# A change to a kernel

A Trainium2 kernel in raw Bass. Each change is traced through the code before it is run; then its result is given, and at the end why.

## The inputs

From the reference program:

~~~python
kernel_name = 'mk_cond_seq_d1_seqx_r4_5a38b0'
_drawn_inputs = setup_inputs
def setup_inputs(seed: int=0):
    np.random.seed(seed)
    _w = jnp.asarray
    def _rec_inputs():
        import jax
        import jax.numpy as jnp
        _rk = jax.random.key(seed)
        x = -0.0003929 + 0.9999 * jax.random.normal(jax.random.fold_in(_rk, 1), (16, 256, 256), jnp.float32)
        _lenS = 256 - jax.random.randint(jax.random.fold_in(_rk, 7), (16,), 0, max(1, 256 // 4) + 1, jnp.int32)
        _lenS2 = 256 - jax.random.randint(jax.random.fold_in(_rk, 8), (16,), 0, max(1, 256 // 4) + 1, jnp.int32)
        cond_256 = -0.0209273 + 1.04763 * jax.random.normal(jax.random.fold_in(_rk, 11), (16, 64), jnp.float32)
        return (x, cond_256)
    x, cond_256 = _rec_inputs()
    def _L0_cond_setup():
        import jax, jax.numpy as jnp
        import numpy as np
        EPS = 1e-06
        def act_quant(x):
            scale = 127.0 / jnp.clip(jnp.max(jnp.abs(x), axis=-1, keepdims=True), 1e-05, None)
            return jnp.clip(jnp.round(x * scale), -128.0, 127.0) / scale
        def weight_quant(w):
            scale = 1.0 / jnp.clip(jnp.mean(jnp.abs(w)), 1e-05, None)
            return jnp.clip(jnp.round(w * scale), -1.0, 1.0) / scale
        key = jax.random.key(seed)
        k0, k1, k2, k3, k4 = jax.random.split(key, 5)
        B, S, D, FF, C = (4, 1024, 256, 1024, 64)
        return {'x': jax.random.normal(k0, (B, S, D), jnp.float32), 'cond': jax.random.normal(k1, (B, C), jnp.float32), 'norm_w': jax.random.normal(k2, (D, C), jnp.float32) * 0.02, 'up_w': jax.random.normal(k3, (2 * FF, D), jnp.float32) * 0.02, 'down_w': jax.random.normal(k4, (D, FF), jnp.float32) * 0.02}
    _L0_cond_all = _L0_cond_setup()
    _L0_cond_in = {k: v for k, v in _L0_cond_all.items() if k in ('norm_w', 'up_w', 'down_w')}
    del _L0_cond_all
    return {'x': x, 'cond_256': cond_256, 'L0_cond_norm_w': _L0_cond_in['norm_w'], 'L0_cond_up_w': _L0_cond_in['up_w'], 'L0_cond_down_w': _L0_cond_in['down_w']}
def setup_inputs(seed=0):
    import zlib
    import numpy as np
    out = dict(_drawn_inputs(seed))
    spreads = {}
    factors = {'cond_256': 8.0, 'L0_cond_norm_w': 8.0}
    for name, (base, spread) in spreads.items():
        noise = np.random.default_rng([zlib.crc32(name.encode()), seed]).standard_normal(out[name].shape)
        drawn = base * np.exp(spread * noise) if base else spread * noise
        out[name] = jnp.asarray(drawn.astype(out[name].dtype))
    for name, factor in factors.items():
        out[name] = (out[name] * factor).astype(out[name].dtype)
    return out
~~~

## The kernel

This version passes the check below.

~~~python
from contextlib import ExitStack
import concourse.bass as bass
from concourse import mybir
P = 128
F32 = mybir.dt.float32
F32R = mybir.dt.float32r
FP16 = mybir.dt.float16
BF16 = mybir.dt.bfloat16
I32 = mybir.dt.int32
ALU = mybir.AluOpType
ACT = mybir.ActivationFunctionType
AX = mybir.AxisListType
EPS = 1e-6
CLIP = 1e-5
QMAX = 127.0
ROUND = 1.5 * 2.0 ** 23
FP16_BIAS = 1536.0
ROUND_FP16 = ROUND + 0x6600
RSQRT_SEED = float(0x5F3759DF)
RSQRT_STEPS = 4
def gated_ffn(nc, x_rows, x_cols, cond_t, norm_t, up_t, down_t, out_rows):
    bodies, _, K, body_tokens = x_cols.shape
    batches, _, per_batch, D = x_rows.shape
    C = cond_t.shape[0]
    UP_BLOCKS, BLOCK = up_t.shape[1], up_t.shape[3]
    HALVES = UP_BLOCKS // 2
    FF = HALVES * BLOCK
    FCH = FF // P
    TILES = body_tokens // P
    ROWS = TILES // per_batch
    TOK = per_batch * P
    assert K * P == D and FCH * P == FF and bodies * ROWS == batches
    with ExitStack() as ctx:
        def sb(name, shape, dt):
            return ctx.enter_context(nc.sbuf_tensor(name, shape, dt))
        def psum(name, shape, dt):
            return ctx.enter_context(nc.psum_tensor(name, shape, dt))
        def sem(name):
            return ctx.enter_context(nc.semaphore(name))
        x_sb = sb("x_sb", [P, batches, per_batch, D], F32)
        xt_sb = sb("xt_sb", [P, bodies, K, body_tokens], F32)
        up_sb = sb("up_sb", [P, UP_BLOCKS, K, BLOCK], F32)
        down_sb = sb("down_sb", [P, FCH, D], F32)
        cond_sb = sb("cond_sb", [C, batches], F32)
        norm_sb = sb("norm_sb", [C, K, P], F32)
        up_hi = sb("up_hi", [P, UP_BLOCKS, K, BLOCK], F32R)
        up_lo = sb("up_lo", [P, UP_BLOCKS, K, BLOCK], F32R)
        xs_hi = sb("xs_hi", [P, ROWS, K, TOK], F32R)
        xs_lo = sb("xs_lo", [P, ROWS, K, TOK], F32R)
        down_round = sb("down_round", [P, FCH, D], F32)
        down_abs = sb("down_abs", [P, FCH, D], F32)
        down_q = sb("down_q", [P, FCH, D], BF16)
        h_q = sb("h_q", [P, 2, FCH, P], BF16)
        gelu = sb("gelu", [P, HALVES, BLOCK], F32)
        h = sb("h", [P, 2, FF], F32)
        h_round = sb("h_round", [P, 2, FF], F32)
        ident = sb("ident", [P, P], FP16)
        ones = sb("ones", [P, P], F32)
        round_bias = sb("round_bias", [P, 1], F32)
        scale_sb = sb("scale_sb", [P, K, batches], F32)
        square = sb("square", [P, TILES, D], F32)
        sumsq = sb("sumsq", [P, TILES], F32)
        ms = sb("ms", [P, TILES], F32)
        rs = sb("rs", [P, TILES], F32)
        rs_next = sb("rs_next", [P, TILES], F32)
        newton = sb("newton", [P, TILES], F32)
        absmax = sb("absmax", [P, HALVES], F32)
        rowmax = sb("rowmax", [P, 1], F32)
        clipped = sb("clipped", [P, 1], F32)
        inverse = sb("inverse", [P, 1], F32)
        quant = sb("quant", [P, 2], F32)
        dequant = sb("dequant", [P, 2], F32)
        down_sum = sb("down_sum", [P, 1], F32)
        down_mean = sb("down_mean", [P, 1], F32)
        down_scale = sb("down_scale", [P, 1], F32)
        down_factor = sb("down_factor", [P, 1], F32)
        gate_ps = [psum(f"gate_ps{c}", [P, BLOCK], F32) for c in range(HALVES)]
        val_ps = [psum(f"val_ps{c}", [P, BLOCK], F32) for c in range(HALVES)]
        turn_ps = [psum(f"turn_ps{n}", [P, FF], FP16) for n in range(2)]
        y_ps = [psum(f"y_ps{n}", [P, 512], F32) for n in range(2)]
        cond_loaded = sem("cond_loaded")
        up_loaded = [sem(f"up_loaded{n}") for n in range(UP_BLOCKS)]
        down_loaded = sem("down_loaded")
        xt_loaded = sem("xt_loaded")
        x_loaded = sem("x_loaded")
        stored = sem("stored")
        ident_zero = sem("ident_zero")
        ident_ready = sem("ident_ready")
        ones_ready = sem("ones_ready")
        bias_ready = sem("bias_ready")
        scale_ps_ready = sem("scale_ps_ready")
        scale_ready = sem("scale_ready")
        up_hi_ready = sem("up_hi_ready")
        up_lo_ready = sem("up_lo_ready")
        down_sum_ready = sem("down_sum_ready")
        down_sum_ps_ready = sem("down_sum_ps_ready")
        down_step = sem("down_step")
        down_q_ready = sem("down_q_ready")
        sumsq_ready = sem("sumsq_ready")
        newton_step = sem("newton_step")
        ms_ready = sem("ms_ready")
        rs_next_ready = sem("rs_next_ready")
        rs_ready = sem("rs_ready")
        xs_hi_ready = sem("xs_hi_ready")
        xs_ready = sem("xs_ready")
        gate_ready = sem("gate_ready")
        val_ready = sem("val_ready")
        gelu_ready = sem("gelu_ready")
        h_ready = sem("h_ready")
        absmax_ready = sem("absmax_ready")
        rowmax_ready = sem("rowmax_ready")
        clipped_ready = sem("clipped_ready")
        inverse_ready = sem("inverse_ready")
        quant_ready = sem("quant_ready")
        dequant_ready = sem("dequant_ready")
        round_ready = sem("round_ready")
        turned = sem("turned")
        h_q_ready = sem("h_q_ready")
        y_ready = sem("y_ready")
        y_done = sem("y_done")
        block = ctx.enter_context(nc.Block())
        @block.sync
        def _(sp):
            sp.dma_start(cond_sb[:, :], cond_t).then_inc(cond_loaded, 16)
            sp.dma_start(norm_sb[:, :, :], norm_t).then_inc(cond_loaded, 16)
            sp.dma_start(xt_sb[:, 0, :, :], x_cols[0]).then_inc(xt_loaded, 16)
            for n in range(UP_BLOCKS):
                sp.dma_start(up_sb[:, n, :, :], up_t[:, n, :, :]).then_inc(up_loaded[n], 16)
                if n == 0:
                    sp.dma_start(x_sb[:, 0:ROWS, :, :], x_rows[0:ROWS].rearrange("b p j d -> p b j d"))\
                        .then_inc(x_loaded, 16)
            sp.dma_start(down_sb[:, :, :], down_t).then_inc(down_loaded, 16)
            with sp.Fori(1, bodies) as i:
                sp.wait_ge(xt_loaded, 16 * i)
                sp.dma_start(xt_sb[:, bass.ds(i, 1), :, :].rearrange("p o k t -> p (o k t)"),
                             x_cols[bass.ds(i, 1)].rearrange("o p k t -> p (o k t)"))\
                    .then_inc(xt_loaded, 16)
                sp.wait_ge(x_loaded, 16 * i)
                sp.dma_start(x_sb[:, bass.ds(i * ROWS, ROWS), :, :],
                             x_rows[bass.ds(i * ROWS, ROWS)].rearrange("b p j d -> p b j d"))\
                    .then_inc(x_loaded, 16)
            with sp.Fori(0, batches) as b:
                sp.wait_ge(y_done, (b + 1) * per_batch)
                sp.dma_start(out_rows[bass.ds(b, 1)].rearrange("o p j d -> (o p) (j d)"),
                             x_sb[:, bass.ds(b, 1), :, :].rearrange("p o j d -> p (o j d)")).then_inc(stored, 16)
            sp.wait_ge(stored, 16 * batches)
        @block.gpsimd
        def _(pool):
            nc.gpsimd.memset(ones[:, :], 1.0).then_inc(ones_ready, 1)
            nc.gpsimd.memset(round_bias[:, :], ROUND_FP16).then_inc(bias_ready, 1)
            nc.gpsimd.memset(ident[:, :], 0.0).then_inc(ident_zero, 1)
            pool.wait_ge(ident_zero, 1)
            nc.gpsimd.affine_select(out=ident[:, :], in_=ident[:, :], compare_op=ALU.not_equal, fill=1.0,
                                    base=0, pattern=[[-1, P]], channel_multiplier=1).then_inc(ident_ready, 1)
        @block.tensor
        def _(pe):
            def parts(b_slot, j):
                tokens = slice((j % per_batch) * P, (j % per_batch + 1) * P)
                for k in range(K):
                    yield k, xs_hi[:, b_slot, k, tokens], up_hi
                    yield k, xs_hi[:, b_slot, k, tokens], up_lo
                    yield k, xs_lo[:, b_slot, k, tokens], up_hi
            def up_product(out, j, n, done):
                every = list(parts(j // per_batch, j))
                for m, (k, x_part, up_part) in enumerate(every):
                    mm = nc.tensor.matmul(out[:, :], x_part, up_part[:, n, k, :],
                                          start=(m == 0), stop=(m == len(every) - 1))
                mm.then_inc(done, 1)
            def gate_half(i, j, c, first):
                t = i * TILES + j
                if first and j == 0:
                    pe.wait_ge(up_hi_ready, 2 * c + 1)
                    pe.wait_ge(up_lo_ready, 2 * c + 1)
                else:
                    pe.wait_ge(gelu_ready, HALVES * (t - 1) + c + 1)
                up_product(gate_ps[c], j, 2 * c, gate_ready)
            def val_half(i, j, c, first):
                t = i * TILES + j
                if first and j == 0:
                    pe.wait_ge(up_hi_ready, 2 * c + 2)
                    pe.wait_ge(up_lo_ready, 2 * c + 2)
                else:
                    pe.wait_ge(h_ready, HALVES * (t - 1) + c + 1)
                up_product(val_ps[c], j, 2 * c + 1, val_ready)
            def turn(t, slot, reused):
                pe.wait_ge(round_ready, t + 1)
                if reused:
                    pe.wait_ge(h_q_ready, t - 1)
                low = h_round[:, slot, :].bitcast(FP16).rearrange("p (f two) -> p f two", two=2)[:, :, 0]
                for n in range(FCH):
                    mm = nc.tensor.transpose(turn_ps[slot][:, n * P:(n + 1) * P],
                                             low[:, n * P:(n + 1) * P], ident[:, :])
                mm.then_inc(turned, 1)
            def down_product(t, slot, reused):
                pe.wait_ge(h_q_ready, t + 1)
                if reused:
                    pe.wait_ge(y_done, t - 1)
                for n in range(FCH):
                    mm = nc.tensor.matmul(y_ps[slot][:, 0:D], h_q[:, slot, n, :], down_q[:, n, :],
                                          start=(n == 0), stop=(n == FCH - 1))
                mm.then_inc(y_ready, 1)
            def body(i, first):
                for j in range(TILES):
                    t = i * TILES + j
                    if j % per_batch == 0:
                        pe.wait_ge(xs_ready, i * ROWS + j // per_batch + 1)
                    gate_half(i, j, 0, first)
                    val_half(i, j, 0, first)
                    gate_half(i, j, 1, first)
                    if not (first and j == 0):
                        turn(t - 1, (j - 1) % 2, not (first and j < 3))
                    val_half(i, j, 1, first)
                    if not (first and j == 0):
                        down_product(t - 1, (j - 1) % 2, not (first and j < 3))
            pe.wait_ge(cond_loaded, 32)
            for k in range(K):
                mm = nc.tensor.matmul(y_ps[1][:, k * batches:(k + 1) * batches], norm_sb[:, k, :], cond_sb[:, :],
                                      start=True, stop=True)
            mm.then_inc(scale_ps_ready, 1)
            pe.wait_ge(ones_ready, 1)
            pe.wait_ge(ident_ready, 1)
            pe.wait_ge(down_sum_ready, 1)
            nc.tensor.matmul(y_ps[0][:, 0:1], ones[:, :], down_sum[:, :], start=True, stop=True)\
                .then_inc(down_sum_ps_ready, 1)
            body(0, True)
            with pe.Fori(1, bodies) as i:
                body(i, False)
            last = bodies * TILES - 1
            turn(last, last % 2, True)
            down_product(last, last % 2, True)
        @block.scalar
        def _(act):
            def sum_of_squares(i, j):
                row = x_sb[:, bass.ds(i * ROWS + j // per_batch, 1), j % per_batch, :]\
                    .rearrange("p o d -> p (o d)")
                nc.scalar.activation(square[:, j, :], row, ACT.Square,
                                     accum_out=sumsq[:, j:j + 1]).then_inc(sumsq_ready, 1)
            def gelu_half(i, j, c, first):
                t = i * TILES + j
                act.wait_ge(gate_ready, HALVES * t + c + 1)
                if j == 0 and c == 0:
                    act.wait_ge(rs_ready, i + 1)
                if not (first and j == 0):
                    act.wait_ge(h_ready, HALVES * (t - 1) + c + 1)
                nc.scalar.activation(gelu[:, c, :], gate_ps[c][:, :], ACT.Gelu,
                                     scale=rs[:, j:j + 1]).then_inc(gelu_ready, 1)
            def round_rows(t, slot, reused):
                act.wait_ge(quant_ready, t + 1)
                if reused:
                    act.wait_ge(turned, t - 1)
                nc.scalar.activation(h_round[:, slot, :], h[:, slot, :], ACT.Identity,
                                     scale=quant[:, slot:slot + 1], bias=round_bias[:, :])\
                    .then_inc(round_ready, 1)
            def body(i, first, last):
                for j in range(TILES):
                    t = i * TILES + j
                    if j == 0 and not last:
                        act.wait_ge(x_loaded, 16 * (i + 2))
                        act.wait_ge(ms_ready, i + 1)
                    gelu_half(i, j, 0, first)
                    if not (first and j == 0):
                        round_rows(t - 1, (j - 1) % 2, not (first and j < 3))
                    if not last:
                        sum_of_squares(i + 1, j)
                    gelu_half(i, j, 1, first)
            act.wait_ge(x_loaded, 16)
            for j in range(TILES):
                sum_of_squares(0, j)
            for n in range(UP_BLOCKS):
                act.wait_ge(up_loaded[n], 16)
                nc.scalar.activation(up_hi[:, n, :, :], up_sb[:, n, :, :], ACT.Copy).then_inc(up_hi_ready, 1)
            act.wait_ge(down_loaded, 16)
            nc.scalar.activation(down_abs[:, :, :], down_sb[:, :, :], ACT.Abs, accum_out=down_sum[:, :])\
                .then_inc(down_sum_ready, 1)
            act.wait_ge(bias_ready, 1)
            body(0, True, False)
            with act.Fori(1, bodies - 1) as i:
                body(i, False, False)
            body(bodies - 1, False, True)
            last = bodies * TILES - 1
            round_rows(last, last % 2, True)
        @block.vector
        def _(dve):
            def rsqrt(i):
                v, y = ms[:, :], rs_next[:, :]
                steps = 3 * RSQRT_STEPS
                dve.wait_ge(sumsq_ready, (i + 1) * TILES)
                nc.vector.tensor_scalar(v, sumsq[:, :], 1.0 / D, EPS, ALU.mult, ALU.add)\
                    .then_inc(ms_ready, 1)
                dve.wait_ge(ms_ready, i + 1)
                nc.vector.tensor_scalar(y.bitcast(I32), v.bitcast(I32), -0.5, RSQRT_SEED, ALU.mult, ALU.add)\
                    .then_inc(newton_step, 1)
                for n in range(RSQRT_STEPS):
                    dve.wait_ge(newton_step, i * steps + 3 * n + 1)
                    nc.vector.scalar_tensor_tensor(newton[:, :], y, -0.5, y, ALU.mult, ALU.mult)\
                        .then_inc(newton_step, 1)
                    dve.wait_ge(newton_step, i * steps + 3 * n + 2)
                    nc.vector.tensor_tensor(newton[:, :], newton[:, :], v, ALU.mult).then_inc(newton_step, 1)
                    dve.wait_ge(newton_step, i * steps + 3 * n + 3)
                    ins = nc.vector.scalar_tensor_tensor(y, newton[:, :], 1.5, y, ALU.add, ALU.mult)
                    if n < RSQRT_STEPS - 1:
                        ins.then_inc(newton_step, 1)
                    else:
                        ins.then_inc(rs_next_ready, 1)
            def next_rsqrt(i, reused):
                if reused:
                    dve.wait_ge(quant_ready, i * TILES)
                dve.wait_ge(rs_next_ready, i + 1)
                nc.vector.tensor_copy(rs[:, :], rs_next[:, :]).then_inc(rs_ready, 1)
            def scaled_parts(i, row, reused):
                b = i * ROWS + row
                if row == 0:
                    dve.wait_ge(xt_loaded, 16 * (i + 1))
                if reused:
                    dve.wait_ge(val_ready, (b - ROWS + 1) * per_batch * HALVES)
                tokens = slice(row * TOK, (row + 1) * TOK)
                for k in range(K):
                    xt = xt_sb[:, bass.ds(i, 1), k, tokens].rearrange("p o t -> p (o t)")
                    nc.vector.tensor_scalar(xs_hi[:, row, k, :], xt, scale_sb[:, k, bass.ds(b, 1)], None, ALU.mult)\
                        .then_inc(xs_hi_ready, 1)
                for k in range(K):
                    xt = xt_sb[:, bass.ds(i, 1), k, tokens].rearrange("p o t -> p (o t)")
                    dve.wait_ge(xs_hi_ready, b * K + k + 1)
                    ins = nc.vector.scalar_tensor_tensor(xs_lo[:, row, k, :], xt, scale_sb[:, k, bass.ds(b, 1)],
                                                         xs_hi[:, row, k, :].bitcast(F32), ALU.mult, ALU.subtract)
                ins.then_inc(xs_ready, 1)
            def h_half(i, j, c, first):
                t = i * TILES + j
                slot = j % 2
                columns = slice(c * BLOCK, (c + 1) * BLOCK)
                dve.wait_ge(val_ready, HALVES * t + c + 1)
                dve.wait_ge(gelu_ready, HALVES * t + c + 1)
                if c == 0 and not (first and j < 2):
                    dve.wait_ge(round_ready, t - 1)
                nc.vector.tensor_tensor(h[:, slot, columns], val_ps[c][:, :], gelu[:, c, :], ALU.mult)\
                    .then_inc(h_ready, 1)
                dve.wait_ge(h_ready, HALVES * t + c + 1)
                nc.vector.tensor_reduce(absmax[:, c:c + 1], h[:, slot, columns], AX.X, ALU.max,
                                        apply_absolute_value=True).then_inc(absmax_ready, 1)
            def row_factors(i, j):
                t = i * TILES + j
                slot = j % 2
                r = rs[:, j:j + 1]
                dve.wait_ge(absmax_ready, HALVES * (t + 1))
                nc.vector.tensor_scalar(rowmax[:, :], absmax[:, 0:1], absmax[:, 1:2], r, ALU.max, ALU.mult)\
                    .then_inc(rowmax_ready, 1)
                dve.wait_ge(rowmax_ready, t + 1)
                nc.vector.tensor_scalar(clipped[:, :], rowmax[:, :], CLIP, None, ALU.max).then_inc(clipped_ready, 1)
                dve.wait_ge(clipped_ready, t + 1)
                nc.vector.reciprocal(inverse[:, :], clipped[:, :]).then_inc(inverse_ready, 1)
                dve.wait_ge(inverse_ready, t + 1)
                nc.vector.tensor_scalar(quant[:, slot:slot + 1], inverse[:, :], r, QMAX, ALU.mult, ALU.mult)\
                    .then_inc(quant_ready, 1)
                nc.vector.tensor_scalar(dequant[:, slot:slot + 1], clipped[:, :], down_factor[:, :], None,
                                        ALU.mult).then_inc(dequant_ready, 1)
            def integers(t, slot, reused):
                dve.wait_ge(turned, t + 1)
                if reused:
                    dve.wait_ge(y_ready, t - 1)
                nc.vector.tensor_scalar(h_q[:, slot, :, :].rearrange("p n t -> p (n t)"), turn_ps[slot][:, :],
                                        -FP16_BIAS, None, ALU.add).then_inc(h_q_ready, 1)
            def result(i, j):
                t = i * TILES + j
                row = x_sb[:, bass.ds(i * ROWS + j // per_batch, 1), j % per_batch, :]\
                    .rearrange("p o d -> p (o d)")
                dve.wait_ge(y_ready, t + 1)
                dve.wait_ge(dequant_ready, t + 1)
                nc.vector.scalar_tensor_tensor(row, y_ps[j % 2][:, 0:D], dequant[:, j % 2:j % 2 + 1], row,
                                               ALU.mult, ALU.add).then_inc(y_done, 1)
            def before(i, j):
                return (i, j - 1) if j else (i - 1, TILES - 1)
            def body(i, first, last):
                for j in range(TILES):
                    t = i * TILES + j
                    h_half(i, j, 0, first)
                    if j == 0:
                        scaled_parts(i, 1, not first)
                    if j == per_batch and not last:
                        scaled_parts(i + 1, 0, True)
                    if not (first and j == 0):
                        integers(t - 1, (j - 1) % 2, not (first and j < 3))
                    if first and j == 0:
                        down_weights()
                    if j == TILES - 1 and not last:
                        rsqrt(i + 1)
                    h_half(i, j, 1, first)
                    row_factors(i, j)
                    if j == TILES - 1 and not last:
                        next_rsqrt(i + 1, True)
                    if not (first and j == 0):
                        result(*before(i, j))
            def down_weights():
                dve.wait_ge(down_sum_ps_ready, 1)
                nc.vector.tensor_scalar(down_mean[:, :], y_ps[0][:, 0:1], 1.0 / (FF * D), CLIP, ALU.mult, ALU.max)\
                    .then_inc(down_step, 1)
                dve.wait_ge(down_step, 1)
                nc.vector.tensor_scalar(down_factor[:, :], down_mean[:, :], 1.0 / QMAX, None, ALU.mult)\
                    .then_inc(down_step, 1)
                nc.vector.reciprocal(down_scale[:, :], down_mean[:, :]).then_inc(down_step, 1)
                dve.wait_ge(down_step, 3)
                dve.wait_ge(down_sum_ready, 1)
                nc.vector.tensor_scalar(down_round[:, :, :], down_sb[:, :, :], down_scale[:, :], 1.0,
                                        ALU.mult, ALU.min).then_inc(down_step, 1)
                dve.wait_ge(down_step, 4)
                nc.vector.tensor_scalar(down_round[:, :, :], down_round[:, :, :], -1.0, ROUND,
                                        ALU.max, ALU.add).then_inc(down_step, 1)
                dve.wait_ge(down_step, 5)
                nc.vector.tensor_scalar(down_q[:, :, :], down_round[:, :, :], -ROUND, None, ALU.add)\
                    .then_inc(down_q_ready, 1)
            dve.wait_ge(scale_ps_ready, 1)
            nc.vector.tensor_scalar(scale_sb[:, :, :].rearrange("p k b -> p (k b)"), y_ps[1][:, 0:K * batches],
                                    1.0, None, ALU.add).then_inc(scale_ready, 1)
            dve.wait_ge(scale_ready, 1)
            scaled_parts(0, 0, False)
            for n in range(UP_BLOCKS):
                dve.wait_ge(up_hi_ready, n + 1)
                nc.vector.tensor_tensor(up_lo[:, n, :, :], up_sb[:, n, :, :], up_hi[:, n, :, :].bitcast(F32),
                                        ALU.subtract).then_inc(up_lo_ready, 1)
                if n == 0:
                    rsqrt(0)
                    next_rsqrt(0, False)
            body(0, True, False)
            with dve.Fori(1, bodies - 1) as i:
                body(i, False, False)
            body(bodies - 1, False, True)
            last = bodies * TILES - 1
            integers(last, last % 2, True)
            result(bodies - 1, TILES - 1)
def kernel(x, cond_256, L0_cond_norm_w, L0_cond_up_w, L0_cond_down_w):
    import numpy as np
    import concourse.bacc as bacc
    from concourse.bass_utils import run_bass_kernel_spmd
    x, cond, norm_w, up_w, down_w = (np.asarray(a) for a in (x, cond_256, L0_cond_norm_w, L0_cond_up_w,
                                                             L0_cond_down_w))
    batches, seq, d = x.shape
    ff = down_w.shape[1]
    per_batch, k, half, body_rows = seq // P, d // P, ff // 2, 2
    x_rows = x.reshape(batches, P, per_batch, d)
    x_cols = x_rows.reshape(batches // body_rows, body_rows, P, per_batch, k, P).transpose(0, 5, 4, 1, 3, 2)
    x_cols = x_cols.reshape(batches // body_rows, P, k, body_rows * seq)
    up_t = up_w.reshape(2, 2, half, k, P)[::-1].transpose(4, 1, 0, 3, 2).reshape(P, 4, k, half)
    down_t = down_w.reshape(d, ff // P, P).transpose(2, 1, 0)
    norm_t = norm_w.reshape(k, P, -1).transpose(2, 0, 1)
    arrays = {"x_rows": x_rows, "x_cols": x_cols, "cond_t": cond.T, "norm_t": norm_t, "up_t": up_t,
              "down_t": down_t}
    arrays = {name: np.ascontiguousarray(a) for name, a in arrays.items()}
    nc = bacc.Bacc("TRN2", target_bir_lowering=False, num_devices=1)
    args = [nc.dram_tensor(name, a.shape, mybir.dt.from_np(a.dtype), kind="ExternalInput").ap()
            for name, a in arrays.items()]
    out = nc.dram_tensor("y_rows", x_rows.shape, F32, kind="ExternalOutput").ap()
    gated_ffn(nc, *args, out)
    r = run_bass_kernel_spmd(nc, [arrays], core_ids=[0])
    return r.results[0]["y_rows"].reshape(batches, seq, d)
~~~

## The check

Each version is built for the chip and then run in the instruction-level simulator with its race detector on. The run must end, and the outputs must be finite and agree with the reference within bounds. A version can fail by a data race, a semaphore race, a deadlock, NaN or inf, wrong values, a read of memory that it has not written, or a refusal by the build. The simulator fills memory that was never written with NaN and refuses most reads of bytes that still belong to an earlier tile.

## Change 1, to the kernel above

~~~diff
--- before.py
+++ after.py
@@ -4,7 +4,6 @@
 P = 128
 F32 = mybir.dt.float32
 F32R = mybir.dt.float32r
-FP16 = mybir.dt.float16
 BF16 = mybir.dt.bfloat16
 I32 = mybir.dt.int32
 ALU = mybir.AluOpType
@@ -14,8 +13,6 @@
 CLIP = 1e-5
 QMAX = 127.0
 ROUND = 1.5 * 2.0 ** 23
-FP16_BIAS = 1536.0
-ROUND_FP16 = ROUND + 0x6600
 RSQRT_SEED = float(0x5F3759DF)
 RSQRT_STEPS = 4
 def gated_ffn(nc, x_rows, x_cols, cond_t, norm_t, up_t, down_t, out_rows):
@@ -52,21 +49,21 @@
         down_q = sb("down_q", [P, FCH, D], BF16)
         h_q = sb("h_q", [P, 2, FCH, P], BF16)
         gelu = sb("gelu", [P, HALVES, BLOCK], F32)
-        h = sb("h", [P, 2, FF], F32)
+        h = sb("h", [P, 2, FF + 1], F32)
         h_round = sb("h_round", [P, 2, FF], F32)
-        ident = sb("ident", [P, P], FP16)
+        h_int = sb("h_int", [P, 2, FF], BF16)
+        scale_sb = sb("scale_sb", [P, K, batches], F32)
         ones = sb("ones", [P, P], F32)
         round_bias = sb("round_bias", [P, 1], F32)
-        scale_sb = sb("scale_sb", [P, K, batches], F32)
         square = sb("square", [P, TILES, D], F32)
         sumsq = sb("sumsq", [P, TILES], F32)
         ms = sb("ms", [P, TILES], F32)
         rs = sb("rs", [P, TILES], F32)
+        rs_quant = sb("rs_quant", [P, TILES], F32)
         rs_next = sb("rs_next", [P, TILES], F32)
         newton = sb("newton", [P, TILES], F32)
-        absmax = sb("absmax", [P, HALVES], F32)
-        rowmax = sb("rowmax", [P, 1], F32)
-        clipped = sb("clipped", [P, 1], F32)
+        absmax = sb("absmax", [P, 1], F32)
+        rowmax = sb("rowmax", [P, 2], F32)
         inverse = sb("inverse", [P, 1], F32)
         quant = sb("quant", [P, 2], F32)
         dequant = sb("dequant", [P, 2], F32)
@@ -76,7 +73,7 @@
         down_factor = sb("down_factor", [P, 1], F32)
         gate_ps = [psum(f"gate_ps{c}", [P, BLOCK], F32) for c in range(HALVES)]
         val_ps = [psum(f"val_ps{c}", [P, BLOCK], F32) for c in range(HALVES)]
-        turn_ps = [psum(f"turn_ps{n}", [P, FF], FP16) for n in range(2)]
+        setup_ps = psum("setup_ps", [P, 512], F32)
         y_ps = [psum(f"y_ps{n}", [P, 512], F32) for n in range(2)]
         cond_loaded = sem("cond_loaded")
         up_loaded = [sem(f"up_loaded{n}") for n in range(UP_BLOCKS)]
@@ -84,8 +81,8 @@
         xt_loaded = sem("xt_loaded")
         x_loaded = sem("x_loaded")
         stored = sem("stored")
-        ident_zero = sem("ident_zero")
-        ident_ready = sem("ident_ready")
+        sp_passed = sem("sp_passed")
+        pool_passed = sem("pool_passed")
         ones_ready = sem("ones_ready")
         bias_ready = sem("bias_ready")
         scale_ps_ready = sem("scale_ps_ready")
@@ -99,7 +96,6 @@
         sumsq_ready = sem("sumsq_ready")
         newton_step = sem("newton_step")
         ms_ready = sem("ms_ready")
-        rs_next_ready = sem("rs_next_ready")
         rs_ready = sem("rs_ready")
         xs_hi_ready = sem("xs_hi_ready")
         xs_ready = sem("xs_ready")
@@ -109,49 +105,103 @@
         h_ready = sem("h_ready")
         absmax_ready = sem("absmax_ready")
         rowmax_ready = sem("rowmax_ready")
-        clipped_ready = sem("clipped_ready")
         inverse_ready = sem("inverse_ready")
         quant_ready = sem("quant_ready")
         dequant_ready = sem("dequant_ready")
         round_ready = sem("round_ready")
-        turned = sem("turned")
-        h_q_ready = sem("h_q_ready")
+        h_int_ready = sem("h_int_ready")
+        turned = [sem(f"turned{n}") for n in range(2)]
         y_ready = sem("y_ready")
         y_done = sem("y_done")
         block = ctx.enter_context(nc.Block())
+        def wait_alone(engine, semaphore, value, passed):
+            engine.wait_ge(semaphore, value)
+            engine.sem_inc(passed, 1)
+        def of_slot(i, j):
+            return i * (TILES // 2) + j // 2
+        def before(i, j):
+            return (i, j - 1) if j >= 1 else (i - 1, j - 1 + TILES)
+        def two_before(i, j):
+            return before(*before(i, j))
         @block.sync
         def _(sp):
-            sp.dma_start(cond_sb[:, :], cond_t).then_inc(cond_loaded, 16)
-            sp.dma_start(norm_sb[:, :, :], norm_t).then_inc(cond_loaded, 16)
-            sp.dma_start(xt_sb[:, 0, :, :], x_cols[0]).then_inc(xt_loaded, 16)
-            for n in range(UP_BLOCKS):
-                sp.dma_start(up_sb[:, n, :, :], up_t[:, n, :, :]).then_inc(up_loaded[n], 16)
-                if n == 0:
-                    sp.dma_start(x_sb[:, 0:ROWS, :, :], x_rows[0:ROWS].rearrange("b p j d -> p b j d"))\
-                        .then_inc(x_loaded, 16)
-            sp.dma_start(down_sb[:, :, :], down_t).then_inc(down_loaded, 16)
-            with sp.Fori(1, bodies) as i:
-                sp.wait_ge(xt_loaded, 16 * i)
+            def load_body(i):
                 sp.dma_start(xt_sb[:, bass.ds(i, 1), :, :].rearrange("p o k t -> p (o k t)"),
                              x_cols[bass.ds(i, 1)].rearrange("o p k t -> p (o k t)"))\
                     .then_inc(xt_loaded, 16)
-                sp.wait_ge(x_loaded, 16 * i)
                 sp.dma_start(x_sb[:, bass.ds(i * ROWS, ROWS), :, :],
                              x_rows[bass.ds(i * ROWS, ROWS)].rearrange("b p j d -> p b j d"))\
                     .then_inc(x_loaded, 16)
-            with sp.Fori(0, batches) as b:
+            def store_row(b):
                 sp.wait_ge(y_done, (b + 1) * per_batch)
                 sp.dma_start(out_rows[bass.ds(b, 1)].rearrange("o p j d -> (o p) (j d)"),
                              x_sb[:, bass.ds(b, 1), :, :].rearrange("p o j d -> p (o j d)")).then_inc(stored, 16)
+            def turn(t, slot, reused):
+                if reused:
+                    wait_alone(sp, y_ready, t - 1, sp_passed)
+                wait_alone(sp, h_int_ready, t + 1, sp_passed)
+                sp.dma_start_transpose(h_q[:, slot, :, :], h_int[:, slot, :]).then_inc(turned[slot], 16)
+            def body(i, first, last):
+                if not last:
+                    sp.wait_ge(xt_loaded, 16 * (i + 1))
+                    sp.wait_ge(x_loaded, 16 * (i + 1))
+                    load_body(i + 1)
+                for j in range(TILES):
+                    turn(i * TILES + j, j % 2, not (first and j < 2))
+                    if j % per_batch == 1 and not (first and j == 1):
+                        store_row(i * ROWS + j // per_batch - 1)
+            sp.dma_start(cond_sb[:, :], cond_t).then_inc(cond_loaded, 16)
+            sp.dma_start(norm_sb[:, :, :], norm_t).then_inc(cond_loaded, 16)
+            sp.dma_start(up_sb[:, 0, :, :], up_t[:, 0, :, :]).then_inc(up_loaded[0], 16)
+            load_body(0)
+            for n in range(1, UP_BLOCKS):
+                sp.dma_start(up_sb[:, n, :, :], up_t[:, n, :, :]).then_inc(up_loaded[n], 16)
+            sp.dma_start(down_sb[:, :, :], down_t).then_inc(down_loaded, 16)
+            body(0, True, False)
+            with sp.Fori(1, bodies - 1) as i:
+                body(i, False, False)
+            body(bodies - 1, False, True)
+            store_row(batches - 1)
             sp.wait_ge(stored, 16 * batches)
         @block.gpsimd
         def _(pool):
+            def rsqrt(i):
+                v, y = ms[:, :], rs_next[:, :]
+                steps = 1 + 4 * RSQRT_STEPS
+                pool_wait(sumsq_ready, (i + 1) * TILES)
+                nc.gpsimd.tensor_scalar(v, sumsq[:, :], 1.0 / D, EPS, ALU.mult, ALU.add).then_inc(ms_ready, 1)
+                pool_wait(ms_ready, i + 1)
+                nc.gpsimd.tensor_scalar(y.bitcast(I32), v.bitcast(I32), -0.5, RSQRT_SEED, ALU.mult, ALU.add)\
+                    .then_inc(newton_step, 1)
+                for n in range(RSQRT_STEPS):
+                    at = i * steps + 4 * n
+                    pool_wait(newton_step, at + 1)
+                    nc.gpsimd.tensor_tensor(newton[:, :], y, y, ALU.mult).then_inc(newton_step, 1)
+                    pool_wait(newton_step, at + 2)
+                    nc.gpsimd.tensor_tensor(newton[:, :], newton[:, :], v, ALU.mult).then_inc(newton_step, 1)
+                    pool_wait(newton_step, at + 3)
+                    nc.gpsimd.tensor_scalar(newton[:, :], newton[:, :], -0.5, 1.5, ALU.mult, ALU.add)\
+                        .then_inc(newton_step, 1)
+                    pool_wait(newton_step, at + 4)
+                    nc.gpsimd.tensor_tensor(y, newton[:, :], y, ALU.mult).then_inc(newton_step, 1)
+                pool_wait(newton_step, (i + 1) * steps)
+            def use_rs(tiles):
+                nc.gpsimd.tensor_scalar(rs_quant[:, tiles], rs_next[:, tiles], QMAX, None, ALU.mult)\
+                    .then_inc(rs_ready, 1)
+                nc.gpsimd.tensor_copy(rs[:, tiles], rs_next[:, tiles]).then_inc(rs_ready, 1)
+            def pool_wait(semaphore, value):
+                wait_alone(pool, semaphore, value, pool_passed)
             nc.gpsimd.memset(ones[:, :], 1.0).then_inc(ones_ready, 1)
-            nc.gpsimd.memset(round_bias[:, :], ROUND_FP16).then_inc(bias_ready, 1)
-            nc.gpsimd.memset(ident[:, :], 0.0).then_inc(ident_zero, 1)
-            pool.wait_ge(ident_zero, 1)
-            nc.gpsimd.affine_select(out=ident[:, :], in_=ident[:, :], compare_op=ALU.not_equal, fill=1.0,
-                                    base=0, pattern=[[-1, P]], channel_multiplier=1).then_inc(ident_ready, 1)
+            nc.gpsimd.memset(round_bias[:, :], ROUND).then_inc(bias_ready, 1)
+            rsqrt(0)
+            use_rs(slice(0, TILES - 1))
+            use_rs(slice(TILES - 1, TILES))
+            with pool.Fori(1, bodies) as i:
+                rsqrt(i)
+                pool_wait(quant_ready, i * TILES - 1)
+                use_rs(slice(0, TILES - 1))
+                pool_wait(quant_ready, i * TILES)
+                use_rs(slice(TILES - 1, TILES))
         @block.tensor
         def _(pe):
             def parts(b_slot, j):
@@ -182,17 +232,9 @@
                 else:
                     pe.wait_ge(h_ready, HALVES * (t - 1) + c + 1)
                 up_product(val_ps[c], j, 2 * c + 1, val_ready)
-            def turn(t, slot, reused):
-                pe.wait_ge(round_ready, t + 1)
-                if reused:
-                    pe.wait_ge(h_q_ready, t - 1)
-                low = h_round[:, slot, :].bitcast(FP16).rearrange("p (f two) -> p f two", two=2)[:, :, 0]
-                for n in range(FCH):
-                    mm = nc.tensor.transpose(turn_ps[slot][:, n * P:(n + 1) * P],
-                                             low[:, n * P:(n + 1) * P], ident[:, :])
-                mm.then_inc(turned, 1)
-            def down_product(t, slot, reused):
-                pe.wait_ge(h_q_ready, t + 1)
+            def down_product(i, j, reused):
+                t, slot = i * TILES + j, j % 2
+                pe.wait_ge(turned[slot], 16 * (of_slot(i, j) + 1))
                 if reused:
                     pe.wait_ge(y_done, t - 1)
                 for n in range(FCH):
@@ -206,28 +248,27 @@
                         pe.wait_ge(xs_ready, i * ROWS + j // per_batch + 1)
                     gate_half(i, j, 0, first)
                     val_half(i, j, 0, first)
+                    if first and j == 1:
+                        pe.wait_ge(ones_ready, 1)
+                        pe.wait_ge(down_sum_ready, 1)
+                        nc.tensor.matmul(setup_ps[:, 0:1], ones[:, :], down_sum[:, :], start=True, stop=True)\
+                            .then_inc(down_sum_ps_ready, 1)
+                    if not (first and j < 2):
+                        if first and j == 2:
+                            pe.wait_ge(down_q_ready, 1)
+                        down_product(*two_before(i, j), not (first and j < 4))
                     gate_half(i, j, 1, first)
-                    if not (first and j == 0):
-                        turn(t - 1, (j - 1) % 2, not (first and j < 3))
                     val_half(i, j, 1, first)
-                    if not (first and j == 0):
-                        down_product(t - 1, (j - 1) % 2, not (first and j < 3))
             pe.wait_ge(cond_loaded, 32)
             for k in range(K):
-                mm = nc.tensor.matmul(y_ps[1][:, k * batches:(k + 1) * batches], norm_sb[:, k, :], cond_sb[:, :],
+                mm = nc.tensor.matmul(setup_ps[:, k * batches:(k + 1) * batches], norm_sb[:, k, :], cond_sb[:, :],
                                       start=True, stop=True)
             mm.then_inc(scale_ps_ready, 1)
-            pe.wait_ge(ones_ready, 1)
-            pe.wait_ge(ident_ready, 1)
-            pe.wait_ge(down_sum_ready, 1)
-            nc.tensor.matmul(y_ps[0][:, 0:1], ones[:, :], down_sum[:, :], start=True, stop=True)\
-                .then_inc(down_sum_ps_ready, 1)
             body(0, True)
             with pe.Fori(1, bodies) as i:
                 body(i, False)
-            last = bodies * TILES - 1
-            turn(last, last % 2, True)
-            down_product(last, last % 2, True)
+            down_product(bodies - 1, TILES - 2, True)
+            down_product(bodies - 1, TILES - 1, True)
         @block.scalar
         def _(act):
             def sum_of_squares(i, j):
@@ -238,8 +279,8 @@
             def gelu_half(i, j, c, first):
                 t = i * TILES + j
                 act.wait_ge(gate_ready, HALVES * t + c + 1)
-                if j == 0 and c == 0:
-                    act.wait_ge(rs_ready, i + 1)
+                if c == 0 and j in (0, TILES - 1):
+                    act.wait_ge(rs_ready, 4 * i + (2 if j == 0 else 4))
                 if not (first and j == 0):
                     act.wait_ge(h_ready, HALVES * (t - 1) + c + 1)
                 nc.scalar.activation(gelu[:, c, :], gate_ps[c][:, :], ACT.Gelu,
@@ -247,8 +288,8 @@
             def round_rows(t, slot, reused):
                 act.wait_ge(quant_ready, t + 1)
                 if reused:
-                    act.wait_ge(turned, t - 1)
-                nc.scalar.activation(h_round[:, slot, :], h[:, slot, :], ACT.Identity,
+                    act.wait_ge(h_int_ready, t - 1)
+                nc.scalar.activation(h_round[:, slot, :], h[:, slot, 0:FF], ACT.Identity,
                                      scale=quant[:, slot:slot + 1], bias=round_bias[:, :])\
                     .then_inc(round_ready, 1)
             def body(i, first, last):
@@ -260,8 +301,9 @@
                     gelu_half(i, j, 0, first)
                     if not (first and j == 0):
                         round_rows(t - 1, (j - 1) % 2, not (first and j < 3))
-                    if not last:
-                        sum_of_squares(i + 1, j)
+                    if j < TILES // 2 and not last:
+                        sum_of_squares(i + 1, 2 * j)
+                        sum_of_squares(i + 1, 2 * j + 1)
                     gelu_half(i, j, 1, first)
             act.wait_ge(x_loaded, 16)
             for j in range(TILES):
@@ -281,32 +323,6 @@
             round_rows(last, last % 2, True)
         @block.vector
         def _(dve):
-            def rsqrt(i):
-                v, y = ms[:, :], rs_next[:, :]
-                steps = 3 * RSQRT_STEPS
-                dve.wait_ge(sumsq_ready, (i + 1) * TILES)
-                nc.vector.tensor_scalar(v, sumsq[:, :], 1.0 / D, EPS, ALU.mult, ALU.add)\
-                    .then_inc(ms_ready, 1)
-                dve.wait_ge(ms_ready, i + 1)
-                nc.vector.tensor_scalar(y.bitcast(I32), v.bitcast(I32), -0.5, RSQRT_SEED, ALU.mult, ALU.add)\
-                    .then_inc(newton_step, 1)
-                for n in range(RSQRT_STEPS):
-                    dve.wait_ge(newton_step, i * steps + 3 * n + 1)
-                    nc.vector.scalar_tensor_tensor(newton[:, :], y, -0.5, y, ALU.mult, ALU.mult)\
-                        .then_inc(newton_step, 1)
-                    dve.wait_ge(newton_step, i * steps + 3 * n + 2)
-                    nc.vector.tensor_tensor(newton[:, :], newton[:, :], v, ALU.mult).then_inc(newton_step, 1)
-                    dve.wait_ge(newton_step, i * steps + 3 * n + 3)
-                    ins = nc.vector.scalar_tensor_tensor(y, newton[:, :], 1.5, y, ALU.add, ALU.mult)
-                    if n < RSQRT_STEPS - 1:
-                        ins.then_inc(newton_step, 1)
-                    else:
-                        ins.then_inc(rs_next_ready, 1)
-            def next_rsqrt(i, reused):
-                if reused:
-                    dve.wait_ge(quant_ready, i * TILES)
-                dve.wait_ge(rs_next_ready, i + 1)
-                nc.vector.tensor_copy(rs[:, :], rs_next[:, :]).then_inc(rs_ready, 1)
             def scaled_parts(i, row, reused):
                 b = i * ROWS + row
                 if row == 0:
@@ -335,30 +351,36 @@
                 nc.vector.tensor_tensor(h[:, slot, columns], val_ps[c][:, :], gelu[:, c, :], ALU.mult)\
                     .then_inc(h_ready, 1)
                 dve.wait_ge(h_ready, HALVES * t + c + 1)
-                nc.vector.tensor_reduce(absmax[:, c:c + 1], h[:, slot, columns], AX.X, ALU.max,
-                                        apply_absolute_value=True).then_inc(absmax_ready, 1)
+                if c == 0:
+                    nc.vector.tensor_reduce(h[:, slot, FF:FF + 1], h[:, slot, columns], AX.X, ALU.max,
+                                            apply_absolute_value=True).then_inc(absmax_ready, 1)
+                else:
+                    dve.wait_ge(absmax_ready, HALVES * t + 1)
+                    nc.vector.tensor_reduce(absmax[:, :], h[:, slot, BLOCK:FF + 1], AX.X, ALU.max,
+                                            apply_absolute_value=True).then_inc(absmax_ready, 1)
             def row_factors(i, j):
                 t = i * TILES + j
                 slot = j % 2
-                r = rs[:, j:j + 1]
                 dve.wait_ge(absmax_ready, HALVES * (t + 1))
-                nc.vector.tensor_scalar(rowmax[:, :], absmax[:, 0:1], absmax[:, 1:2], r, ALU.max, ALU.mult)\
+                nc.vector.tensor_scalar(rowmax[:, slot:slot + 1], absmax[:, :], rs[:, j:j + 1], CLIP, ALU.mult, ALU.max)\
                     .then_inc(rowmax_ready, 1)
+                if j in (0, TILES - 1):
+                    dve.wait_ge(rs_ready, 4 * i + (2 if j == 0 else 4))
                 dve.wait_ge(rowmax_ready, t + 1)
-                nc.vector.tensor_scalar(clipped[:, :], rowmax[:, :], CLIP, None, ALU.max).then_inc(clipped_ready, 1)
-                dve.wait_ge(clipped_ready, t + 1)
-                nc.vector.reciprocal(inverse[:, :], clipped[:, :]).then_inc(inverse_ready, 1)
+                nc.vector.reciprocal(inverse[:, :], rowmax[:, slot:slot + 1]).then_inc(inverse_ready, 1)
                 dve.wait_ge(inverse_ready, t + 1)
-                nc.vector.tensor_scalar(quant[:, slot:slot + 1], inverse[:, :], r, QMAX, ALU.mult, ALU.mult)\
+                nc.vector.tensor_tensor(quant[:, slot:slot + 1], rs_quant[:, j:j + 1], inverse[:, :], ALU.mult)\
                     .then_inc(quant_ready, 1)
-                nc.vector.tensor_scalar(dequant[:, slot:slot + 1], clipped[:, :], down_factor[:, :], None,
-                                        ALU.mult).then_inc(dequant_ready, 1)
-            def integers(t, slot, reused):
-                dve.wait_ge(turned, t + 1)
+            def row_results(t, slot):
+                nc.vector.tensor_scalar(dequant[:, slot:slot + 1], rowmax[:, slot:slot + 1], down_factor[:, :],
+                                        None, ALU.mult).then_inc(dequant_ready, 1)
+            def integers(i, j, reused):
+                t, slot = i * TILES + j, j % 2
+                dve.wait_ge(round_ready, t + 1)
                 if reused:
-                    dve.wait_ge(y_ready, t - 1)
-                nc.vector.tensor_scalar(h_q[:, slot, :, :].rearrange("p n t -> p (n t)"), turn_ps[slot][:, :],
-                                        -FP16_BIAS, None, ALU.add).then_inc(h_q_ready, 1)
+                    dve.wait_ge(turned[slot], 16 * of_slot(i, j))
+                nc.vector.tensor_scalar(h_int[:, slot, :], h_round[:, slot, :], -ROUND, None, ALU.add)\
+                    .then_inc(h_int_ready, 1)
             def result(i, j):
                 t = i * TILES + j
                 row = x_sb[:, bass.ds(i * ROWS + j // per_batch, 1), j % per_batch, :]\
@@ -367,31 +389,26 @@
                 dve.wait_ge(dequant_ready, t + 1)
                 nc.vector.scalar_tensor_tensor(row, y_ps[j % 2][:, 0:D], dequant[:, j % 2:j % 2 + 1], row,
                                                ALU.mult, ALU.add).then_inc(y_done, 1)
-            def before(i, j):
-                return (i, j - 1) if j else (i - 1, TILES - 1)
             def body(i, first, last):
                 for j in range(TILES):
                     t = i * TILES + j
                     h_half(i, j, 0, first)
+                    if not (first and j == 0):
+                        integers(*before(i, j), not (first and j < 3))
+                        if first and j == 1:
+                            down_weights()
+                        row_results(t - 1, (j - 1) % 2)
+                    if not (first and j < 2):
+                        result(*two_before(i, j))
                     if j == 0:
                         scaled_parts(i, 1, not first)
                     if j == per_batch and not last:
                         scaled_parts(i + 1, 0, True)
-                    if not (first and j == 0):
-                        integers(t - 1, (j - 1) % 2, not (first and j < 3))
-                    if first and j == 0:
-                        down_weights()
-                    if j == TILES - 1 and not last:
-                        rsqrt(i + 1)
                     h_half(i, j, 1, first)
                     row_factors(i, j)
-                    if j == TILES - 1 and not last:
-                        next_rsqrt(i + 1, True)
-                    if not (first and j == 0):
-                        result(*before(i, j))
             def down_weights():
                 dve.wait_ge(down_sum_ps_ready, 1)
-                nc.vector.tensor_scalar(down_mean[:, :], y_ps[0][:, 0:1], 1.0 / (FF * D), CLIP, ALU.mult, ALU.max)\
+                nc.vector.tensor_scalar(down_mean[:, :], setup_ps[:, 0:1], 1.0 / (FF * D), CLIP, ALU.mult, ALU.max)\
                     .then_inc(down_step, 1)
                 dve.wait_ge(down_step, 1)
                 nc.vector.tensor_scalar(down_factor[:, :], down_mean[:, :], 1.0 / QMAX, None, ALU.mult)\
@@ -408,7 +425,7 @@
                 nc.vector.tensor_scalar(down_q[:, :, :], down_round[:, :, :], -ROUND, None, ALU.add)\
                     .then_inc(down_q_ready, 1)
             dve.wait_ge(scale_ps_ready, 1)
-            nc.vector.tensor_scalar(scale_sb[:, :, :].rearrange("p k b -> p (k b)"), y_ps[1][:, 0:K * batches],
+            nc.vector.tensor_scalar(scale_sb[:, :, :].rearrange("p k b -> p (k b)"), setup_ps[:, 0:K * batches],
                                     1.0, None, ALU.add).then_inc(scale_ready, 1)
             dve.wait_ge(scale_ready, 1)
             scaled_parts(0, 0, False)
@@ -416,15 +433,14 @@
                 dve.wait_ge(up_hi_ready, n + 1)
                 nc.vector.tensor_tensor(up_lo[:, n, :, :], up_sb[:, n, :, :], up_hi[:, n, :, :].bitcast(F32),
                                         ALU.subtract).then_inc(up_lo_ready, 1)
-                if n == 0:
-                    rsqrt(0)
-                    next_rsqrt(0, False)
             body(0, True, False)
             with dve.Fori(1, bodies - 1) as i:
                 body(i, False, False)
             body(bodies - 1, False, True)
             last = bodies * TILES - 1
-            integers(last, last % 2, True)
+            integers(bodies - 1, TILES - 1, True)
+            row_results(last, last % 2)
+            result(bodies - 1, TILES - 2)
             result(bodies - 1, TILES - 1)
 def kernel(x, cond_256, L0_cond_norm_w, L0_cond_up_w, L0_cond_down_w):
     import numpy as np
~~~

### Trace

1. Hunks, in order.
 - Constants: `FP16`, `FP16_BIAS` and `ROUND_FP16` go.
 - Buffers: `h` becomes [P,2,FF+1]; `h_int`, `rs_quant` and a two-column `rowmax` are added; `ident` and `clipped` go; `absmax` is [P,1].
 - PSUM: `turn_ps` (two banks) gives way to one `setup_ps`.
 - Semaphores: `sp_passed`, `pool_passed`, `h_int_ready` and `turned[2]` are added.
 - SP: per-body loads, DMA transposes and stores move into `body(i, first, last)`.
 - Pool: takes over `rsqrt`, and `use_rs` writes `rs_quant` and `rs`.
 - PE: loses `turn`; `down_product` lags two tiles; the `down_sum` matmul moves to tile 1.
 - ACT: `rs_ready` values change, `round_rows` waits on `h_int_ready`, and the square sums run two per tile in the first half of the body.
 - DVE: absmax is folded through column FF; `row_results`, `integers` and `result` move.

2. Sizes: batches=16, per_batch=2, D=256, K=2, FF=1024, BLOCK=512, TILES=4, ROWS=2, bodies=8. PSUM holds gate 2, val 2, setup 1 and y 2, so 7 banks of 8. SBUF growth is about 4 KiB for `h_int`, on large buffers that sum to roughly 180 KiB per partition, well below the 208 KiB usable.

3. Is the transpose legal? `sp.dma_start_transpose(h_q[:, slot, :, :], h_int[:, slot, :])` is issued from SP, on bf16, with 128 partitions and an SBUF destination. The Trainium skill's DMA page asks for HWDGE, a 2-byte dtype, a partition count that is a multiple of 16 and an SBUF target. All four hold, and only SP transposes.

4. Does `row_factors` read `rs` too early? The `rowmax` instruction reads `rs[:, j:j+1]` and `wait_ge(rs_ready, ...)` comes after it. For t=0, `h_half` has already waited on `gelu_ready` >= 1, and that Gelu was issued after ACT's `rs_ready` >= 2. The two increments of the first `use_rs` make 2, the second being the copy into `rs`. For j=3 the value is 4 and the chain is the same. The order is closed through ACT.

5. Can Pool overwrite `rs` while it is read? For i=1 it waits `quant_ready` >= 3 before columns 0 to 2. The third quant is tile 2, and its `rowmax` and both Gelus precede it. Column 3 waits for 4. Closed. Newton steps: 1+16=17 per body, and `at + 1` to `at + 4` match the increments.

6. Slot reuse. `integers(0,2)` waits `turned[0]` >= 16*of_slot(0,2)=16, so tile 0's transpose has landed. `turn(2)` waits `y_ready` >= 1, tile 0's product. `down_product(0,2)` waits `turned[0]` >= 32. Since `turn(2)` follows `y_ready` >= 1, and that product needed `turned[0]` >= 16, only one DMA per slot semaphore is in flight. `setup_ps` column 0 is rewritten at tile 1, after `xs_ready`, which depends on the read into `scale_sb`. All of these close.

7. SP queue in program order: `load_body(0)` raises `x_loaded` to 16. `body(0)` waits 16 and issues `load_body(1)`, giving 32. Then come `turn(0)`, `turn(1)`, `turn(2)`, `turn(3)` and `store_row(0)`. Only then does `body(1)` issue `load_body(2)`, giving 48. The old SP loop issued every load without waiting for any compute.

8. Can body 0 get through its turns? `turn(0)` needs `h_int_ready` >= 1, produced by `integers(0,0)` in DVE j=1. `turn(1)` comes at j=2 and `turn(2)` at j=3. DVE reaches these since PE j=1 sends the `down_sum` product before `down_weights` needs it. ACT body 0 needs `x_loaded` >= 32, which `load_body(1)` supplies. No stall so far.

9. `turn(3)`: `wait_alone(sp, h_int_ready, t + 1, sp_passed)` asks for 4. The fourth increment is `integers(*before(1, 0), ...)`, meaning tile 3, in DVE body 1 at j=0. It stands after `h_half(1, 0, 0, False)`, which waits `gelu_ready` >= 2*4+0+1 = 9. It also waits `round_ready` >= 4 itself.

10. Who makes `gelu_ready` 9 and `round_ready` 4? ACT body 1, j=0. Its unchanged opening lines are `act.wait_ge(x_loaded, 16 * (i + 2))`, which is 48, and `act.wait_ge(ms_ready, i + 1)`. Both `gelu_half(1, 0, 0, ...)` and `round_rows(3, 1, ...)` come after them. Body 0 of ACT produced exactly 8 Gelus and 3 roundings.

11. Could 48 arrive some other way? The only increments of `x_loaded` are in `load_body`, 16 each. By the time SP sits in `turn(3)` only bodies 0 and 1 are loaded, so the value is 32. `load_body(2)` stands behind `turn(3)` on the same queue, and a blocked wait holds everything after it. The cycle is: SP waits for `h_int_ready` 4, DVE for `gelu_ready` 9, ACT for `x_loaded` 48, SP's next body.

12. The remaining engines offer no exit. PE may go on into body 1, but then stops at `gelu_ready` or `h_ready`. Pool's `rsqrt(1)` gets its 8 square sums from ACT body 0 and does not touch `x_loaded`.

13. The accesses weighed in steps 4 to 6 are ordered and no build rule is broken, so no earlier fault shows. The cycle of steps 9 to 11 depends on no timing, since each side is program order plus fixed counts. The forecast is a hang at the boundary from body 0 to body 1.

Verdict before the run: it deadlocks (chance of passing: 3 in 100).

### Result

The version deadlocked.

~~~text
DeadlockException: Deadlock detected!
simulate(): machine quiescent with 29 timeline(s) still parked — deadlock:
  core 0 I-1145: parked on SemWait { wait: SyncWait { sync_type: semaphore, id: 129, ant_name: Some("gelu_ready"), wait_mode: sem_ge_reg, wait_value: None, wait_reg: Some("DVE_tmp_1140") }, receive_overhead_ns: 11 }
  core 0 I-287: parked on SemWait { wait: SyncWait { sync_type: semaphore, id: 121, ant_name: Some("sumsq_ready"), wait_mode: sem_ge_reg, wait_value: None, wait_reg: Some("Pool_tmp_284") }, receive_overhead_ns: 8 }
  core 0 I-612: parked on SemWait { wait: SyncWait { sync_type: semaphore, id: 129, ant_name: Some("gelu_ready"), wait_mode: sem_ge_reg, wait_value: None, wait_reg: Some("PE_tmp_609") }, receive_overhead_ns: 29 }
  core 0 I-79: parked on SemWait { wait: SyncWait { sync_type: semaphore, id: 137, ant_name: Some("h_int_ready"), wait_mode: sem_ge_imm, wait_value: Some(4), wait_reg: None }, receive_overhead_ns: 0 }
  core 0 I-838: parked on S
~~~

## Trying a fix

Steps 9 to 11: I-79 parked on `h_int_ready` 4 is SP's `turn(3)`; I-1145, by its DVE register, is likely `gelu_ready` 9; ACT's line is cut. ACT must give body 1's first Gelu and tile 3's rounding before waiting for loads only its square sums read.

~~~diff
--- before.py
+++ after.py
@@ -296,10 +296,10 @@
                 for j in range(TILES):
                     t = i * TILES + j
+                    gelu_half(i, j, 0, first)
+                    if not (first and j == 0):
+                        round_rows(t - 1, (j - 1) % 2, not (first and j < 3))
                     if j == 0 and not last:
                         act.wait_ge(x_loaded, 16 * (i + 2))
                         act.wait_ge(ms_ready, i + 1)
-                    gelu_half(i, j, 0, first)
-                    if not (first and j == 0):
-                        round_rows(t - 1, (j - 1) % 2, not (first and j < 3))
                     if j < TILES // 2 and not last:
                         sum_of_squares(i + 1, 2 * j)
~~~

`gelu_half(i, 0, 0)` and `round_rows(4i-1)` now precede the `x_loaded` wait, so DVE can raise `h_int_ready` to 4i, SP can finish its last turn and issue `load_body(i+1)`. Both waits still precede the first square sum, so `x_sb` and `sumsq` stay guarded, and no count changes. The remaining risk is a fault in later bodies that the hang hid, in the transposed values or a semaphore order; the recounted tail waits all resolve. Chance of passing: 85 in 100.

The patched version passed the check.

The run confirms that moving ACT's two waits later ends the hang; by the counts only `x_loaded` was unmet, since Pool's `rsqrt(1)` raises `ms_ready` to 2. The patched version was not run on a chip. The patch cures the fault with no order added. "loads only its square sums read" is false: `result` on DVE also reads those `x_sb` rows, ordered through the square sums and `rs`. Loads still queue behind SP's turns, so the old loop's lookahead stays given up; issuing `load_body` further ahead on SP would also do.

## Why change 1 failed

The deciding rule comes from the code: one engine's program is followed in order, so a load queued behind a wait cannot feed that wait. Before the change SP's loads waited only for earlier loads. A chip would hang too: the counts are fixed and no timing enters. The Trainium skill's page on debugging hangs names an unsatisfiable set of semaphore waits as a cause.

The trace in hindsight. The forecast of a hang was right. Steps 9 to 11 decided it, after step 7 set out SP's order.

Step 12 is false in one count: "Pool's `rsqrt(1)` gets its 8 square sums from ACT body 0". The wait is for 8, but four increments come from the loop of `sum_of_squares(0, j)` before the bodies and four from body 0. The conclusion stands: Pool passes `rsqrt(1)`, and its park on `sumsq_ready` fits `rsqrt(2)`, which needs 12.

The passing run of the patched version leaves the transpose of step 3, the `rs` order of steps 4 and 5 and the slot reuse of step 6 accepted by the check; on a chip they are not run.

To carry over. When loads stand on a queue between waits on compute, take each of those waits and find the load counts that other engines must see before they can meet it, including a prefetch such as `16 * (i + 2)` that stands ahead of the needed work. The queue must have issued those loads before that wait. A higher count awaited only after the needed work, as in the patch, does no harm.
